# A change to a kernel

A Trainium2 kernel in raw Bass. Each change is traced through the code before it is run; then its result is given, and at the end why.

## The inputs

From the reference program:

~~~python
kernel_name = 'mk_hybrid_d2_jaxref_r4_2a8d07'
~~~

The reference program's inputs, by name, type and shape:

~~~text
L0_attn_a_x: float32 [2, 2048, 256]
L0_attn_a_W_in: float32 [256, 512]
L0_attn_a_W_xproj: float32 [256, 128]
L0_attn_a_W_dt: float32 [64, 256]
L0_attn_a_b_dt: float32 [256]
L0_attn_a_W_out: float32 [256, 256]
L0_attn_a_b_out: float32 [256]
L0_attn_a_W_res: float32 [256, 32]
L0_attn_a_A_log: float32 [16]
L0_attn_b_attn_W: float32 [256, 512]
L0_attn_b_attn_b: float32 [512]
L0_attn_b_freq_W: float32 [512, 64]
L0_attn_b_freq_b: float32 [64]
L0_attn_b_out_W: float32 [128, 256]
L0_attn_b_out_b: float32 [256]
L0_attn_b_proj_W: float32 [256, 256]
L0_attn_b_proj_b: float32 [256]
L0_attn_b_identity: float32 [256]
L0_ffn_slot_init: float32 [64, 256]
L0_ffn_w1: float32 [512, 128]
L0_ffn_b1: float32 [128]
L0_ffn_w2: float32 [128, 64]
L0_ffn_b2: float32 [64]
L0_ffn_tau: float32 [1]
L0_ffn_Wih: float32 [768, 256]
L0_ffn_Whh: float32 [768, 256]
L0_ffn_bih: float32 [768]
L0_ffn_bhh: float32 [768]
L0_ffn_wq: float32 [256, 64]
L0_ffn_bq: float32 [64]
L0_ffn_wk: float32 [256, 64]
L0_ffn_bk: float32 [64]
L0_ffn_wv: float32 [256, 256]
L0_ffn_bv: float32 [256]
L0_ffn_ln_g: float32 [256]
L0_ffn_ln_b: float32 [256]
L0_ffn_wvp: float32 [256, 256]
L0_ffn_bvp: float32 [256]
L0_ffn_wo: float32 [256, 256]
L0_ffn_bo: float32 [256]
L1_attn_a_W_in: float32 [1024, 256]
L1_attn_a_conv_w: float32 [512, 4]
L1_attn_a_conv_b: float32 [512]
L1_attn_a_k_ssm: float32 [512, 1024]
L1_attn_a_D_skip: float32 [512]
L1_attn_a_W_out: float32 [256, 512]
L1_attn_b_Wq: float32 [256, 256]
L1_attn_b_Wk: float32 [256, 256]
L1_attn_b_Wv: float32 [256, 256]
L1_attn_b_Wo: float32 [256, 256]
L1_ffn_W1: float32 [1024, 256]
L1_ffn_b1: float32 [1024]
L1_ffn_W2: float32 [256, 1024]
L1_ffn_b2: float32 [256]
~~~

## The kernel

This version passes the check below. Parts that the changes do not touch are left out, as marked.

~~~python
import numpy as np
from contextlib import ExitStack
import concourse.bass as bass
from concourse import mybir
F32 = mybir.dt.float32
I32 = mybir.dt.int32
ACT = mybir.ActivationFunctionType
ALU = mybir.AluOpType
AX = mybir.AxisListType
P = 128
B, T, D = 2, 2048, 256
NT = B * T // P
TB = T // P
# ... lines 14 to 17 left out
class Phase:
    def __init__(self, nc, name):
        self.nc, self.name, self.stack, self.sems = nc, name, ExitStack(), []
# ... lines 21 to 27 left out
    def sb(self, name, shape, dt=F32):
        return self.stack.enter_context(self.nc.sbuf_tensor(f"{self.name}_{name}", shape, dt))
    def ps(self, name, shape):
        return self.stack.enter_context(self.nc.psum_tensor(f"{self.name}_{name}", shape, F32))
    def sem(self, name):
        self.sems.append(self.nc.alloc_semaphore(f"{self.name}_{name}"))
        return self.sems[-1]
def load_phase(nc, env):
    ins = env["ins"]
    with Phase(nc, "load") as ph:
        loaded = ph.sem("loaded")
# ... lines 39 to 139 left out
N, R = 16, 64
E = 4
# ... lines 142 to 148 left out
def scan_inputs_phase(nc, env):
    ins, xnT, table, gate = env["ins"], env["xnT"], env["table"], env["gate"]
# ... lines 151 to 153 left out
    with Phase(nc, "prep") as ph:
# ... lines 155 to 180 left out
        loaded, rep_done, zeroed, pad_done = ph.sem("loaded"), ph.sem("rep_done"), ph.sem("zeroed"), ph.sem("pad_done")
# ... lines 182 to 184 left out
        abs_done, exp_done, log_done = ph.sem("abs_done"), ph.sem("exp_done"), ph.sem("log_done")
# ... lines 186 to 189 left out
        with nc.Block() as block:
            @block.sync
            def _(sp):
# ... lines 193 to 198 left out
                for b in range(B):
                    sp.dma_start(scratch[b, T:T + PAD, :], zero[:, :]).then_inc(pad_done, 16)
# ... lines 201 to 208 left out
            def _(pool):
                nc.gpsimd.memset(table[:, T:T + PAD, :], 0.0).then_inc(zeroed, 1)
# ... lines 211 to 217 left out
                with pool.Fori(0, TURNS) as i:
                    pool.wait_ge(xz_done, i * B + 1)
                    for b in range(B):
                        nc.gpsimd.tensor_copy(xt[:, b, :, :], xnT[:, :, bass.ds(i * P + b * T, P)]).then_inc(xt_done, 1)
            @block.tensor
            def _(pe):
# ... lines 224 to 226 left out
                with pe.Fori(0, TURNS) as i:
# ... lines 228 to 246 left out
                    for b in range(B):
                        for q in range(6):
                            dst = (p_t0[b * N * E:(b + 1) * N * E, q, :] if q < 4 else p_t1[b * N * E:(b + 1) * N * E, q - 4, :])
# ... lines 250 to 260 left out
            def _(act):
# ... lines 262 to 264 left out
                with act.Fori(0, TURNS // 2) as pair:
                    for s in range(2):
# ... lines 267 to 285 left out
                        nc.scalar.activation(e[:, :], absx[:, :], ACT.Exp, scale=-1.0).then_inc(exp_done, 1)
                        act.wait_ge(exp_done, i + 1)
# ... lines 288 to 294 left out
            def _(dve):
                dve.sem_inc(dts_done, 2)
                with dve.Fori(0, TURNS // 2) as pair:
                    for s in range(2):
                        i = pair * 2 + s
                        dve.wait_ge(exp_done, i + 1)
# ... lines 301 to 338 left out
DVE_STEP = ["c0", "c1", "w0", "w1", "sq0", "sq1", "r2", "n2", "bx0", "bx1", "uw0", "uw1", "h0", "h1", "nh", "hp", "dot", "dl", "F", "s", "V"]
ACT_STEP = ["al", "l", "M", "ln2", "E", "rsq", "L1", "R", "th2", "l2", "mag", "lnh", "nsq", "lm", "lnn", "ru", "rs", "cm"]
PE_STEP = ["carrier", "y"]
STEPS = {"dve": (DVE_STEP, "h0"), "act": (ACT_STEP, "l2"), "pe": (PE_STEP, "carrier")}
def scan_phase(nc, env):
    ins, table, gate, gated = env["ins"], env["table"], env["gate"], env["xnT"]
# ... lines 345 to 350 left out
    with Phase(nc, "scan") as ph:
# ... lines 352 to 374 left out
        tab_in, mask_in, bx_first, al_first = ph.sem("tab_in"), ph.sem("mask_in"), ph.sem("bx_first"), ph.sem("al_first")
        y_out, left, cleared, taken = ph.sem("y_out"), ph.sem("left"), ph.sem("cleared"), ph.sem("taken")
        counts = [{who: ph.sem(f"{who}_steps{par}") for who in STEPS} for par in range(2)]
        DMAS = B * E
        def after(engine, who, name, par, k):
            if k < 0:
                par, k = 1 - par, CS - 1
            engine.wait_ge(counts[par][who], k * len(STEPS[who][0]) + STEPS[who][0].index(name) + 1)
        def before_step_0(engine, who):
            order, first = STEPS[who]
            engine.sem_inc(counts[1][who], FINAL[who] - (len(order) - order.index(first)))
# ... lines 386 to 390 left out
        with nc.Block() as block:
            @block.sync
            def _(sp):
# ... lines 394 to 399 left out
                def load(par, t0):
                    for b in range(B):
                        for e in range(E):
                            src = scratch[b, bass.ds(t0, CS), e * 2 * J:(e + 1) * 2 * J].unsqueeze(0).to_broadcast([N, CS, 2 * J])
                            dst = step_in[b * N * E + e:(b + 1) * N * E:E, par, :, :, :].rearrange("p t f j -> p t (f j)")
                            sp.dma_start(dst, src).then_inc(dma_in[par], 16)
                load(0, 0)
                sp.sem_inc(cleared, CLEARS)
                with sp.Fori(0, NCH // 2) as i:
                    for par in range(2):
# ... lines 410 to 413 left out
                        sp.sem_inc(taken, 1)
# ... lines 415 to 420 left out
            def _(pool):
# ... lines 422 to 424 left out
                def tables(par, t0, n):
                    nc.gpsimd.tensor_copy(tab[:, par, :, :], table[:, bass.ds(t0, CS), :]).then_inc(tab_in, 1)
                    pool.wait_ge(tab_in, n + 1)
                    pool.sem_inc(taken, 1)
                    nc.gpsimd.tensor_tensor(c_masked[:, par, :, :, :],
                                            tab[:, par, :, 4:6].unsqueeze(3).to_broadcast([P, CS, 2, 8]),
                                            y_mask[:, :].unsqueeze(1).unsqueeze(1).to_broadcast([P, CS, 2, 8]), ALU.mult).then_inc(mask_in, 1)
                tables(0, 0, 0)
                with pool.Fori(0, NCH // 2) as i:
                    for par in range(2):
                        n = i * 2 + par
                        pool.wait_ge(cleared, (n + 1) * CLEARS)
                        pool.sem_inc(taken, 1)
# ... lines 438 to 442 left out
            def _(pe):
# ... lines 444 to 459 left out
                with pe.Fori(0, NCH // 2) as i:
                    for par in range(2):
                        n = i * 2 + par
                        pe.wait_ge(cleared, (n + 1) * CLEARS)
                        pe.wait_ge(mask_in, n + 1)
                        pe.sem_inc(taken, 1)
# ... lines 466 to 479 left out
            def _(act):
# ... lines 481 to 487 left out
                def op(par, dst, src, func, **kw):
                    nc.scalar.activation(dst, src, func, **kw).then_inc(counts[par]["act"], 1)
# ... lines 490 to 513 left out
                with act.Fori(0, NCH // 2) as i:
                    for par in range(2):
                        n = i * 2 + par
                        act.wait_ge(cleared, (n + 1) * CLEARS)
                        act.sem_inc(taken, 1)
# ... lines 519 to 542 left out
            def _(dve):
# ... lines 544 to 589 left out
                with dve.Fori(0, NCH // 2) as i:
                    for par in range(2):
# ... lines 592 to 594 left out
                        dve.sem_inc(taken, 1)
                        for k in range(CS):
# ... lines 597 to 612 left out
                            if k == CS - 1:
                                dve.wait_ge(dma_in[nxt], ((n + 1) // 2 + 1) * (DMAS * 16))
                                dve.wait_ge(tab_in, n + 2)
                                dve.sem_inc(taken, 1)
# ... lines 617 to 629 left out
    ins, x, gated = env["ins"], env["x"], env["xnT"]
# ... lines 631 to 635 left out
        loaded, yt_done, o_done, added = ph.sem("loaded"), ph.sem("yt_done"), ph.sem("o_done"), ph.sem("added")
# ... lines 637 to 674 left out
SLOTS, TOPK = 64, 8
DQ, DH = D // 4, D // 2
NEG = -3.0e38
NEG_MASK = -1.0e30
class Chain:
    def __init__(self, sem, names):
        self.sem, self.names = sem, names.split()
    def after(self, engine, name):
        engine.wait_ge(self.sem, self.names.index(name) + 1)
    def before(self, engine, name):
        if self.names.index(name):
            engine.wait_ge(self.sem, self.names.index(name))
# ... lines 687 to 694 left out
def route_phase(nc, env, name):
    ins, xnT, xn, alphaT = env["ins"], env["xnT"], env["xn"], env["alphaT"]
    G = 4
    with Phase(nc, name) as ph:
# ... lines 699 to 725 left out
        loaded, filled, first = ph.sem("loaded"), ph.sem("filled"), ph.sem("first")
        h_done, gelu_done, l_done, logits_done = ph.sem("h_done"), ph.sem("gelu_done"), ph.sem("l_done"), ph.sem("logits_done")
        lg_done, top_done, neg_done, rest_done = ph.sem("lg_done"), ph.sem("top_done"), ph.sem("neg_done"), ph.sem("rest_done")
        ex_done, picked_done, inv_done, alpha_done = ph.sem("ex_done"), ph.sem("picked_done"), ph.sem("inv_done"), ph.sem("alpha_done")
        t_done, t_copied, sums_done = ph.sem("t_done"), ph.sem("t_copied"), ph.sem("sums_done")
        taken = ph.sem("taken")
        chain = Chain(first, "abs_tau tau mean mean_copied bias bias1")
        turns_a, turns_b = NT // G // 2, TB // G // 2
        with nc.Block() as block:
# ... lines 735 to 744 left out
            def _(pool):
                nc.gpsimd.memset(zeros[:, :], 0.0).then_inc(filled, 1)
                nc.gpsimd.memset(inv_slots[:, :], 1.0 / SLOTS).then_inc(filled, 1)
                for b in range(B):
                    with pool.Fori(0, turns_b) as i:
                        for s in range(2):
                            g0 = b * TB + (i * 2 + s) * G
                            pool.wait_ge(logits_done, b * (TB // G) + i * 2 + s + 3)
                            pool.wait_ge(picked_done, (b * (TB // G) + i * 2 + s + 1) * G)
                            nc.gpsimd.tensor_copy(lg[:, s, :, :], logits[:, bass.ds(g0, G), :]).then_inc(lg_done, 1)
            @block.tensor
            def _(pe):
# ... lines 757 to 768 left out
                with pe.Fori(0, turns_a) as i:
# ... lines 770 to 776 left out
                    for s in range(2):
# ... lines 778 to 780 left out
                        for g in range(G):
                            dst = p_l[s][:, g * SLOTS:(g + 1) * SLOTS]
# ... lines 783 to 785 left out
                for b in range(B):
                    nc.tensor.matmul(p_s[b][0:SLOTS, 0:D + 1], zeros[:, 0:SLOTS], zeros[:, :], start=True, stop=False)
                    with pe.Fori(0, turns_b) as i:
                        for s in range(2):
# ... lines 790 to 796 left out
                            pe.sem_inc(taken, 1)
                            for g in range(G):
                                last = nc.tensor.transpose(p_t[s][0:SLOTS, g * P:(g + 1) * P], alpha[:, s, g, :], env["ident"][:, :])
# ... lines 800 to 832 left out
            def _(dve):
                chain.after(dve, "abs_tau")
                nc.vector.tensor_scalar(abs_tau[:, :], abs_tau[:, :], 0.1, None, ALU.add).then_inc(inv_done, 1)
                dve.wait_ge(inv_done, 1)
# ... lines 837 to 846 left out
                for b in range(B):
                    with dve.Fori(0, turns_b) as i:
                        for s in range(2):
                            n = b * (TB // G) + i * 2 + s
                            dve.wait_ge(lg_done, n + 1)
                            dve.sem_inc(taken, 1)
# ... lines 853 to 864 left out
                            nc.vector.reciprocal(inv[:, s, :], total[:, s, :]).then_inc(inv_done, 1)
                            dve.wait_ge(inv_done, n + 2)
# ... lines 867 to 871 left out
def slot_phase(nc, env, name):
    ins, slots, sums, values = env["ins"], env["slots"], env["slot_sums"], env["slot_values"]
    W = {"wihT": ("c_WihT", 3 * D), "whhT": ("c_WhhT", 3 * D), "wq": ("L0_ffn_wq", DQ), "wk": ("L0_ffn_wk", DQ),
         "wv": ("L0_ffn_wv", D), "wvp": ("L0_ffn_wvp", D), "wo": ("L0_ffn_wo", D)}
    with Phase(nc, name) as ph:
# ... lines 877 to 881 left out
        mask = ph.sb("mask", [P, P])
# ... lines 883 to 886 left out
        qT, kT, v = ph.sb("qT", [DQ, P]), ph.sb("kT", [DQ, P]), ph.sb("v", [P, D])
# ... lines 888 to 892 left out
        loaded, done, sub = ph.sem("loaded"), ph.sem("done"), ph.sem("sub")
# ... lines 894 to 896 left out
        with nc.Block() as block:
            @block.sync
            def _(sp):
# ... lines 900 to 910 left out
                sp.dma_start(mask[:, :], ins["c_slot_mask"]).then_inc(loaded, 16)
            @block.tensor
            def _(pe):
# ... lines 914 to 917 left out
                        last = nc.tensor.transpose(dst[:, k * P:(k + 1) * P], src[:, k * P:(k + 1) * P], env["ident"][:, :])
# ... lines 919 to 940 left out
                nc.tensor.matmul(p_a[:, 0:P], qT[:, :], kT[:, :], start=True, stop=True).then_inc(done, 1)
# ... lines 942 to 1004 left out
    ins, x, alphaT, values = env["ins"], env["x"], env["alphaT"], env["slot_values"]
# ... lines 1006 to 1009 left out
        loaded, filled, at_done, o_done, added = ph.sem("loaded"), ph.sem("filled"), ph.sem("at_done"), ph.sem("o_done"), ph.sem("added")
# ... lines 1011 to 1061 left out
LEAD = T // 2
EPS_MAX = 1e-6
GT = 512
# ... lines 1065 to 1069 left out
def mix_start_phase(nc, env):
    ins, xnT, parts, mix, mix_bias = env["ins"], env["xnT"], env["parts"], env["mix"], env["mix_bias"]
    with Phase(nc, "mix0") as ph:
# ... lines 1073 to 1085 left out
        loaded, first, filled = ph.sem("loaded"), ph.sem("first"), ph.sem("filled")
        q_done, q_copied, f_done, f_copied = ph.sem("q_done"), ph.sem("q_copied"), ph.sem("f_done"), ph.sem("f_copied")
        taken = ph.sem("taken")
        chain = Chain(first, "wide freq wT_p wT prod prod_copied lead bias_p bias_copied")
        DMAS = 4 + 3 * KD + 2 * KD + 2
        with nc.Block() as block:
            @block.sync
            def _(sp):
# ... lines 1094 to 1103 left out
                for half in range(2):
                    sp.dma_start(env["freq_bias"][half * NF:(half + 1) * NF, :], column(ins["L0_attn_b_freq_b"])).then_inc(loaded, 16)
# ... lines 1106 to 1119 left out
                    last = nc.tensor.transpose(p_a[:, k * P:(k + 1) * P], mix[:, k * P:(k + 1) * P], env["ident"][:, :])
# ... lines 1121 to 1147 left out
            def _(act):
# ... lines 1149 to 1157 left out
                for b in range(B):
                    with act.Fori(0, NG // B // 2) as i:
                        for s in range(2):
# ... lines 1161 to 1166 left out
                            act.sem_inc(taken, 1)
                            nc.scalar.activation(parts[:, 0, b, bass.ds((i * 2 + s) * GT + LEAD, GT)], p_f[s][:, :], ACT.Copy).then_inc(f_copied, 1)
def mix_levels_phase(nc, env):
    ins, parts, mix, mix_bias, q_out = env["ins"], env["parts"], env["mix"], env["mix_bias"], env["q_out"]
    GP = GT // P
    W = D + 2 * NF
    with Phase(nc, "mix") as ph:
        sel = ph.sb("sel", [P, 2, P])
        g = ph.sb("g", [P, 2, GT])
        turns, off, red, arg, sc = (ph.sb(n, [P, 2, GT]) for n in ("turns", "off", "red", "arg", "sc"))
# ... lines 1177 to 1182 left out
        loaded, taken = ph.sem("loaded"), ph.sem("taken")
        f_done, g_done, red_done, arg_done, sc_done = (ph.sem(n) for n in ("f_done", "g_done", "red_done", "arg_done", "sc_done"))
        z_done, zb_done, max_done, inv_done, scaled_done = (ph.sem(n) for n in ("z_done", "zb_done", "max_done", "inv_done", "scaled_done"))
        q_done, t_done, parts_done = ph.sem("q_done"), ph.sem("t_done"), ph.sem("parts_done")
        REDUCE = 4
        with nc.Block() as block:
# ... lines 1189 to 1193 left out
            def _(pe):
                def freqs(level, j, m):
# ... lines 1196 to 1198 left out
                    place = level % 2 * (B * (LEAD + T)) + start
                    pe.wait_ge(g_done, m + 1)
                    pe.wait_ge(parts_done, m + 1)
                    pe.sem_inc(taken, 1)
                    nc.tensor.matmul(p_f[slot][:, :], sel[:, 0, :], flat[:, bass.ds(LEAD + place - (1 << level), GT)], start=True, stop=False)
                    nc.tensor.matmul(p_f[slot][:, :], sel[:, 1, :], flat[:, bass.ds(LEAD + place, GT)], start=False, stop=True).then_inc(f_done, 1)
# ... lines 1205 to 1215 left out
                with pe.Fori(0, LEVELS) as level:
                    for j in range(NG):
# ... lines 1218 to 1223 left out
                        pe.sem_inc(taken, 1)
                        for k in range(GP):
                            last = nc.tensor.transpose(p_t[j % 2][:, k * P:(k + 1) * P], scaled[:, j % 2, k, :], env["ident"][:, :])
                        last.then_inc(t_done, 1)
            @block.scalar
            def _(act):
# ... lines 1230 to 1243 left out
                with act.Fori(0, LEVELS) as level:
                    for j in range(NG):
# ... lines 1246 to 1248 left out
                        act.wait_ge(inv_done, m + 1)
# ... lines 1250 to 1254 left out
                        act.sem_inc(taken, 1)
# ... lines 1256 to 1259 left out
            def _(pool):
                def clamp(j, m):
                    pool.wait_ge(red_done, m * REDUCE + REDUCE)
                    pool.sem_inc(taken, 1)
# ... lines 1264 to 1270 left out
            def _(dve):
                def reduce(j, m):
                    s = j % 2
                    dve.wait_ge(g_done, m + 3)
                    nc.vector.tensor_scalar(turns[:, s, :], g[:, s, :], 1.0 / (2.0 * np.pi), ROUND, ALU.mult, ALU.add).then_inc(red_done, 1)
                    dve.wait_ge(red_done, m * REDUCE + 1)
                    nc.vector.tensor_scalar(off[:, s, :], turns[:, s, :], ROUND, -TWO_PI_HI, ALU.subtract, ALU.mult).then_inc(red_done, 1)
                    dve.wait_ge(red_done, m * REDUCE + 2)
                    nc.vector.tensor_tensor(red[:, s, :], g[:, s, :], off[:, s, :], ALU.add).then_inc(red_done, 1)
                    dve.wait_ge(red_done, m * REDUCE + 3)
                    nc.vector.scalar_tensor_tensor(red[:, s, :], off[:, s, :], TWO_PI_LO / TWO_PI_HI, red[:, s, :], ALU.mult, ALU.add).then_inc(red_done, 1)
# ... lines 1282 to 1284 left out
                with dve.Fori(0, LEVELS) as level:
                    for j in range(NG):
# ... lines 1287 to 1294 left out
                        nc.vector.tensor_reduce(out=big[:, s, :], in_=zb[:, s, :, 0:D], axis=AX.X, op=ALU.max, apply_absolute_value=True).then_inc(max_done, 1)
                        dve.wait_ge(max_done, m * 2 + 1)
                        nc.vector.tensor_scalar(big[:, s, :], big[:, s, :], EPS_MAX, None, ALU.add).then_inc(max_done, 1)
                        dve.wait_ge(max_done, m * 2 + 2)
                        nc.vector.reciprocal(inv[:, s, :], big[:, s, :]).then_inc(inv_done, 1)
                        reduce(j + 2, m + 2)
def mix_output_phase(nc, env):
    ins, x, xnT, q_out = env["ins"], env["x"], env["xnT"], env["q_out"]
# ... lines 1303 to 1311 left out
        loaded, xt_done, v_done, y_done, t_done, yt_done, o_done, added = (
            ph.sem(n) for n in ("loaded", "xt_done", "v_done", "y_done", "t_done", "yt_done", "o_done", "added"))
# ... lines 1314 to 1344 left out
                            last = nc.tensor.matmul(p_t[s][:, k * P:(k + 1) * P], y[:, s, k * P:(k + 1) * P], env["ident"][:, :], start=True, stop=True)
# ... lines 1346 to 1392 left out
def ternary_phase(nc, env, name):
    ins, x, xnT = env["ins"], env["x"], env["xnT"]
    GP = GT // P
# ... lines 1396 to 1404 left out
        loaded, first = ph.sem("loaded"), ph.sem("first")
# ... lines 1406 to 1478 left out
NB = 256
BT = NB // P
BLOCKS = T // NB
# ... lines 1482 to 1485 left out
def long_filter_phase(nc, env):
    ins, spectra, forward = env["ins"], env["filter_spectra"], env["forward"]
    with Phase(nc, "filter") as ph:
# ... lines 1489 to 1492 left out
        loaded, skip_added, k_done, k_copied, summed = (ph.sem(n) for n in ("loaded", "skip_added", "k_done", "k_copied", "summed"))
        with nc.Block() as block:
# ... lines 1495 to 1521 left out
            def _(dve):
                dve.wait_ge(loaded, 64)
                nc.vector.tensor_tensor(taps[0:1, 0, :], taps[0:1, 0, :], skip[:, :], ALU.add).then_inc(skip_added, 1)
                for l in range(LAGS):
                    dve.wait_ge(k_copied, 4 * min(l + 1, KB))
                    for mt in range(2):
                        for c in range(2):
                            minus = (mt + c) % 2 == 0
                            dst, shifted = spectra[:, l, mt, c, :], k_spec[:, max(l - 1, 0), mt, 1 - c, :]
                            if l == 0:
                                nc.vector.tensor_copy(dst, k_spec[:, l, mt, c, :]).then_inc(summed, 1)
                            elif l == KB:
                                nc.vector.tensor_scalar(dst, shifted, -1.0 if minus else 1.0, None, ALU.mult).then_inc(summed, 1)
                            else:
                                nc.vector.tensor_tensor(dst, k_spec[:, l, mt, c, :], shifted, ALU.subtract if minus else ALU.add).then_inc(summed, 1)
def convolution_phase(nc, env):
    ins, x, xnT = env["ins"], env["x"], env["xnT"]
    G, forward, inverse = env["filter_spectra"], env["forward"], env["inverse"]
    STEPS = range(-1, BLOCKS + 2)
    HALO = TAPS - 1
    with Phase(nc, "conv") as ph:
# ... lines 1543 to 1555 left out
        loaded = ph.sem("loaded")
# ... lines 1557 to 1561 left out
        taken = ph.sem("taken")
# ... lines 1563 to 1567 left out
        BATCH_OPS = sum(2 * ops(i) for i in range(BLOCKS))
# ... lines 1569 to 1572 left out
        with nc.Block() as block:
# ... lines 1574 to 1622 left out
                                    last = nc.tensor.transpose(p_f[t][:, ct * P:(ct + 1) * P], u[:, ct, t * P:(t + 1) * P], env["ident"][:, :])
# ... lines 1624 to 1668 left out
            def multiply(engine, sem, b, i, mt, chans):
                m, n = b * BLOCKS + i, chans.stop - chans.start
                base = b * BATCH_OPS + ops_before(i, mt) + 1
                engine.wait_ge(f_copied, (m + 1) * 4 + 2 * mt + 2)
                for l in range(lags(i)):
                    if l != 1:
                        engine.wait_ge(sem, base + max(4 * l - 2, 0))
# ... lines 1676 to 1684 left out
                    engine.wait_ge(sem, base + 4 * l - 1)
                    engine.tensor_tensor(by_re[:, :, chans], by_re[:, :, chans], t_re[:, :, chans], ALU.add).then_inc(sem, 1)
                    engine.wait_ge(sem, base + 4 * l)
                    engine.tensor_tensor(by_im[:, :, chans], by_im[:, :, chans], t_im[:, :, chans], ALU.add).then_inc(sem, 1)
                engine.wait_ge(sem, base + 4 * lags(i) - 2)
# ... lines 1690 to 1693 left out
            def _(pool):
                pool.sem_inc(pw_p, 1)
                with pool.Fori(0, B) as b:
                    for i in STEPS:
                        m = b * BLOCKS + i
                        if inside(i + 1):
                            if i + 1 == 0:
                                pool.wait_ge(x_copied, m + 2)
                                pool.sem_inc(taken, 1)
                                nc.gpsimd.memset(xT[:, :, 0:HALO], 0.0).then_inc(halo_done, 1)
                            else:
                                pool.wait_ge(filtered, (m + 1) * (CT * HALO))
                                pool.sem_inc(taken, 1)
# ... lines 1707 to 1749 left out
HEADS, HD = 16, 16
THETA = 10000.0
PARTS = 3
HG = 4
GROUPS = B * HEADS // HG
TERMS = [(0, 0), (0, 1), (0, 2), (1, 0), (1, 1), (2, 0)]
ROWS = len(TERMS) * HD
VW = 32
BF16 = mybir.dt.bfloat16
def attention_inputs_phase(nc, env):
    ins, xnT, v, scratch = env["ins"], env["xnT"], env["v"], env["qk_scratch"]
    GP = GT // P
    UNITS = 4
    with Phase(nc, "qkv") as ph:
# ... lines 1764 to 1771 left out
        loaded, w_done, t_done, rot_done, part_done, rest_done = (
            ph.sem(n) for n in ("loaded", "w_done", "t_done", "rot_done", "part_done", "rest_done"))
        stored = [ph.sem(f"stored{s}") for s in range(2)]
        last_done, xt_done, v_done, v_copied, taken = (ph.sem(n) for n in ("last_done", "xt_done", "v_done", "v_copied", "taken"))
        GB = NG // B
        with nc.Block() as block:
            @block.sync
            def _(sp):
# ... lines 1780 to 1785 left out
                for b in range(B):
                    with sp.Fori(0, GB) as i:
                        for u in range(UNITS):
                            m = (b * GB + i) * UNITS + u
                            sp.wait_ge(last_done, m + 1)
                            dst = scratch[u // 2, b, :, u % 2 * P:(u % 2 + 1) * P, bass.ds(i * GT, GT)].rearrange("r p t -> p r t")
                            sp.dma_start(dst, parts[:, u % 2, :, :]).then_inc(stored[u % 2], 16)
# ... lines 1793 to 1795 left out
            def _(pool):
                pool.sem_inc(rest_done, 2)
                with pool.Fori(0, NG) as g:
                    for u in range(UNITS):
                        m, s = g * UNITS + u, u % 2
                        pool.wait_ge(v_done, m + 1)
                        pool.sem_inc(taken, 1)
# ... lines 1803 to 1840 left out
            def _(act):
                act.sem_inc(v_copied, 2)
                with act.Fori(0, NG) as g:
                    for u in range(UNITS):
                        m, s = g * UNITS + u, u % 2
                        act.wait_ge(rot_done, m + 1)
                        act.wait_ge(stored[s], (g * (UNITS // 2) + u // 2) * 16 + 16)
                        nc.scalar.activation(parts[:, s, 0, :], rot[:, s, :], ACT.Copy).then_inc(part_done, 1)
                        act.wait_ge(v_done, m + 3)
                        act.sem_inc(taken, 1)
                        nc.scalar.activation(v[:, bass.ds(m, 1), :].rearrange("p o d -> p (o d)"), p_v[s][:, 0:D], ACT.Copy).then_inc(v_copied, 1)
                        act.wait_ge(rest_done, m + 3)
                        nc.scalar.activation(parts[:, s, 1, :], rest[:, s, :], ACT.Copy).then_inc(part_done, 1)
def attention_phase(nc, env):
    ins, v, out, scratch = env["ins"], env["v"], env["attended"], env["qk_scratch"]
    CHUNKS = T // GT
    GP = GT // P
# ... lines 1858 to 1863 stand in the diff
    TOP_STEP = FIRST_STEP + -(-len(PIECES) // PER_STEP) + 1
    with Phase(nc, "attn") as ph:
        def half(name, shape):
# ... lines 1867 to 1874 stand in the diff
        top = ph.sb("top", [P, UNITS])
        top_rest = ph.sb("top_rest", [P, UNITS])
        top_parts = half("top_parts", [P, PARTS, UNITS])
        top_rows = half("top_rows", [UNITS, PARTS, P])
        o_sum = ph.sb("o_sum", [P, GT])
        inv = ph.sb("inv", [P, GP, HG])
        ps = ph.ps("ps", [P, 8, GT])
        loaded, filled, masked = ph.sem("loaded"), ph.sem("filled"), ph.sem("masked")
# ... lines 1883 to 1898 stand in the diff
                        for n, term in enumerate(TERMS):
                            src = scratch[w, bass.ds(b, 1), term[w], bass.ds(hg * (HG * HD), HG * HD), :] if not isinstance(it, int) else \
                                scratch[w, b:b + 1, term[w], hg * HG * HD:(hg + 1) * HG * HD, :]
                            sp.dma_start(dst[n * HD:(n + 1) * HD, :, :], src.rearrange("o (h d) t -> d (o h) t", d=HD)).then_inc(qk_in[s], 16)
                sp.sem_inc(top_in, 16)
                load(0, 0)
                load(1, 1)
                def move_rows(s, m):
                    sp.wait_ge(top_copied, m + 1)
                    for r in range(PARTS):
                        sp.dma_start(qT[s][ROWS + r:ROWS + r + 1, :, :].rearrange("o h t -> o (h t)"), top_rows[:, r, :]).then_inc(top_in, 16)
                move_rows(0, 0)
                with sp.Fori(0, GROUPS // 2) as i:
                    for s in range(2):
                        it = i * 2 + s
                        move_rows(1 - s, it + 1)
                        sp.wait_ge(pv_done, (it + 1) * len(STEPS) + 1)
                        load(s, (it + 2) % GROUPS)
                sp.wait_ge(top_in, (GROUPS + 1) * (PARTS * 16) + 16)
                for s in range(2):
                    sp.wait_ge(qk_in[s], (GROUPS // 2 + 1) * LOADS * 16)
            @block.gpsimd
            def _(pool):
                for s in range(2):
                    nc.gpsimd.memset(kT[s][ROWS:ROWS + PARTS, :, :], 1.0).then_inc(filled, 1)
                    pool.wait_ge(filled, s + 1)
                for s in range(2):
                    nc.gpsimd.memset(vs[s][:, :, :, HD:VW], 0.0).then_inc(filled, 1)
                pool.wait_ge(filled, 4)
                for s in range(2):
                    nc.gpsimd.memset(vs[s][:, :, :, HD:HD + 1], 1.0).then_inc(filled, 1)
                def copy_v(s, it):
                    b, hg = it // (GROUPS // B), it % (GROUPS // B)
# ... lines 1932 to 1949 stand in the diff
                    place = ps[:, TOP_BANK + u % 2, :]
# ... lines 1951 to 1964 stand in the diff
                        last = nc.tensor.matmul(ps[0:UNITS, TOP_BANK, r * P:(r + 1) * P], top_parts[:, r, :], ident[:, :], start=True, stop=True)
                    last.then_inc(top_t, 1)
                def scores(it, s, n, pair):
                    c, kt = STEPS[n]
                    off = max(kt - GP * c, 0) * P
                    pe.wait_ge(exp_done, it * PAIRS + 2 * n + pair + 1)
                    for hh in range(2):
                        h = 2 * pair + hh
# ... lines 1973 to 1990 stand in the diff
                        last = nc.tensor.matmul(ps[h * VW:(h + 1) * VW, SUM_BANK + c % 2, off:], vs[s][:, kt, h, :], pT[(2 * n + pair) % 4][:, h % 2, off:],
                                                start=(kt == 0), stop=(kt == GP * (c + 1) - 1))
                    if pair:
                        last.then_inc(pv_done, 1)
                def turned(it, c):
                    pe.wait_ge(o_copied, it * CHUNKS + c + 1)
                    for g in range(GP):
                        last = nc.tensor.transpose(ps[:, SUM_BANK + c % 2, g * P:(g + 1) * P], o_sum[:, g * P:(g + 1) * P], env["ident"][:, :])
                    last.then_inc(o_t, 1)
                pe.wait_ge(qk_in[0], LOADS * 16)
# ... lines 2001 to 2003 left out
                with pe.Fori(0, GROUPS // 2) as i:
                    for s in range(2):
# ... lines 2006 to 2008 left out
                        for n, (c, kt) in enumerate(STEPS):
# ... lines 2010 to 2013 left out
                            for pair in range(2):
                                scores(it, s, n, pair)
                                for u in pieces[1 * pair:1 + 1 * pair]:
                                    piece(it + 1, 1 - s, u)
                            for pair in range(2):
# ... lines 2019 to 2026 left out
                        for pair in range(2):
                            values(it, s, len(STEPS) - 1, pair)
                        turned(it, CHUNKS - 1)
            @block.scalar
            def _(act):
                nc.scalar.preload_act_table_set(EXP_LN)
                act.sem_inc(exp_done, 2)
                def copy_top(m):
                    act.wait_ge(top_t, m + 1)
                    act.wait_ge(top_in, m * (PARTS * 16) + 16)
                    nc.scalar.activation(top_rows[:, :, :], ps[0:UNITS, TOP_BANK, 0:PARTS * P].rearrange("p (r q) -> p r q", r=PARTS), ACT.Copy).then_inc(top_copied, 1)
                copy_top(0)
                with act.Fori(0, GROUPS // 2) as i:
                    for s in range(2):
                        it = i * 2 + s
                        for n, (c, kt) in enumerate(STEPS):
                            off = max(kt - GP * c, 0) * P
                            for pair in range(2):
                                r = 2 * n + pair
                                act.wait_ge(s_done, it * PAIRS + r + 1)
                                if n >= 2:
                                    act.wait_ge(pv_done, it * len(STEPS) + n)
                                nc.scalar.activation(pT[r % 4][:, :, off:], ps[:, 2 * pair:2 * pair + 2, off:], ACT.Exp).then_inc(exp_done, 1)
                            if n == TOP_STEP:
# ... lines 2051 to 2067 stand in the diff
                    dve.wait_ge(top_done, m * 5 + 1)
                    nc.vector.tensor_scalar(top_parts[:, 0, :], top[:, :], -1.0, None, ALU.mult).then_inc(top_done, 1)
                    dve.wait_ge(top_done, m * 5 + 2)
                    nc.vector.scalar_tensor_tensor(top_rest[:, :], top[:, :], -1.0, top_parts[:, 0, :], ALU.mult, ALU.subtract).then_inc(top_done, 1)
                    dve.wait_ge(top_done, m * 5 + 3)
                    nc.vector.tensor_copy(top_parts[:, 1, :], top_rest[:, :]).then_inc(top_done, 1)
                    dve.wait_ge(top_done, m * 5 + 4)
                    nc.vector.tensor_tensor(top_parts[:, 2, :], top_rest[:, :], top_parts[:, 1, :], ALU.subtract).then_inc(top_done, 1)
                def copy_sums(it, c):
                    steps = sum(GP * (k + 1) for k in range(c + 1))
                    dve.wait_ge(pv_done, it * len(STEPS) + steps + 1)
                    nc.vector.tensor_copy(o_sum[:, :], ps[:, SUM_BANK + c % 2, :]).then_inc(o_copied, 1)
                def divide(it, c):
                    b, hg = it // (GROUPS // B), it % (GROUPS // B)
                    turned = ps[:, SUM_BANK + c % 2, :].rearrange("p (g h w) -> p g h w", g=GP, h=HG)
                    dve.wait_ge(o_t, it * CHUNKS + c + 1)
                    nc.vector.reciprocal(inv[:, :, :], turned[:, :, :, HD]).then_inc(inv_done, 1)
                    dve.wait_ge(inv_done, it * CHUNKS + c + 1)
                    dst = out[:, bass.ds(b * TB + c * GP, GP), bass.ds(hg * (HG * HD), HG * HD)].rearrange("p g (h d) -> p g h d", d=HD)
                    nc.vector.tensor_tensor(dst, turned[:, :, :, 0:HD], inv[:, :, :].unsqueeze(3).to_broadcast([P, GP, HG, HD]), ALU.mult).then_inc(divided, 1)
# ... lines 2088 to 2090 left out
                with dve.Fori(0, GROUPS // 2) as i:
                    for s in range(2):
                        it = i * 2 + s
                        for n, (c, kt) in enumerate(STEPS):
# ... lines 2095 to 2105 left out
    ins, x, y = env["ins"], env["x"], env["attended"]
# ... lines 2107 to 2112 left out
        loaded, y_done, t_done, yt_done, o_done, added = (ph.sem(n) for n in ("loaded", "y_done", "t_done", "yt_done", "o_done", "added"))
# ... lines 2114 to 2141 left out
                            last = nc.tensor.matmul(p_t[s][:, k * P:(k + 1) * P], yt[:, s, k * P:(k + 1) * P], env["ident"][:, :], start=True, stop=True)
# ... lines 2143 to 2168 left out
def host_layout(**inputs):
    arrays = {n: np.ascontiguousarray(a) for n, a in inputs.items()}
    arrays["c_ident"] = np.eye(P, dtype=np.float32)
    p = np.arange(P)
    b, n, e = p // (N * E), p // E % N, p % E
    m = np.arange(8)
    arrays["c_y_mask"] = ((e[:, None] % 2 == m // 4) & (e[:, None] // 2 == m // 2 % 2) & (b[:, None] == m % 2)).astype(np.float32)
    arrays["c_mean"] = ((p[:, None] % 32) // E == np.arange(32) // E).astype(np.float32) / np.float32(D)
    phase = np.linspace(0.0, 2.0 * np.pi * (1.0 - 1.0 / N), N)[n]
    arrays["c_h_start"] = (H_START * np.stack([np.cos(phase), np.sin(phase)], -1)).astype(np.float32)
    arrays["c_WihT"] = np.ascontiguousarray(arrays["L0_ffn_Wih"].T)
    arrays["c_WhhT"] = np.ascontiguousarray(arrays["L0_ffn_Whh"].T)
    arrays["c_W1T"] = np.ascontiguousarray(arrays["L1_ffn_W1"].T)
    arrays["c_W2T"] = np.ascontiguousarray(arrays["L1_ffn_W2"].T)
    slot_batch = p // SLOTS
    arrays["c_slot_mask"] = np.where(slot_batch[:, None] == slot_batch[None, :], 0.0, NEG_MASK).astype(np.float32)
    arrays["c_kT"] = np.ascontiguousarray(arrays["L1_attn_a_k_ssm"].T)
    arrays["c_conv_W_inT"] = np.ascontiguousarray(arrays["L1_attn_a_W_in"].T)
    arrays["c_conv_W_outT"] = np.ascontiguousarray(arrays["L1_attn_a_W_out"].T)
    token, odd, half = np.arange(NB), np.arange(2), np.arange(NB // 2)
    angle = np.pi * (2 * (2 * half[None, None, :] + odd[None, :, None]) + 1) * token[:, None, None] / (2 * NB)
    waves = np.stack([np.cos(angle), -np.sin(angle)], 2)
    arrays["c_forward"] = np.ascontiguousarray(waves.reshape(BT, P, 2, 2, NB // 2).transpose(1, 0, 2, 3, 4).astype(np.float32))
    arrays["c_inverse"] = np.ascontiguousarray((waves / NB).transpose(3, 1, 2, 0).astype(np.float32))
    for w in ("Wq", "Wk", "Wv", "Wo"):
        arrays[f"c_{w}T"] = np.ascontiguousarray(arrays[f"L1_attn_b_{w}"].T)
    for w in ("Wq", "Wk"):
        arrays[f"c_{w}T_pair"] = np.ascontiguousarray(arrays[f"c_{w}T"].reshape(D, D // 2, 2)[:, :, ::-1].reshape(D, D))
    inv_freq = np.float32(THETA) ** (-np.arange(0, HD, 2, dtype=np.float32) / np.float32(HD))
# ... lines 2198 to 2205 stand in the diff
    same_freq = p[:, None] % NF == p[None, :] % NF
    arrays["c_part"] = np.stack([same_freq & (p[:, None] // NF == part) for part in range(2)]).astype(np.float32)
    return arrays
def program(nc, env):
    with ExitStack() as stack:
        for name, shape in (("x", [P, NT, D]), ("xnT", [P, KD, NT * P]), ("ident", [P, P]),
                            ("ln_eps", [P, 1]), ("ones", [P, P]), ("unit_bias", [P, 1])):
            env[name] = stack.enter_context(nc.sbuf_tensor(name, shape, F32))
        env["scratch"] = nc.dram_tensor("scan_scratch", (B, T + PAD, 2 * D), F32, kind="Internal").ap()
        env["qk_scratch"] = nc.dram_tensor("qk_scratch", (2, B, PARTS, D, T), BF16, kind="Internal").ap()
        phases = [load_phase, recurrence_layer, slot_layer("ffn1"), mixing_layer, slot_layer("ffn2"), convolution_layer,
# ... lines 2217 to 2219 left out
def kernel(**inputs):
# ... lines 2221 to 2223 left out
    arrays = host_layout(**inputs)
    ins = {name: nc.dram_tensor(name, a.shape, mybir.dt.from_np(a.dtype), kind="ExternalInput").ap() for name, a in arrays.items()}
    out = nc.dram_tensor("out", (B, T, D), F32, kind="ExternalOutput").ap()
    program(nc, {"ins": ins, "out": out})
    return run_bass_kernel_spmd(nc, [arrays], core_ids=[0]).results[0]["out"]
~~~

## The check

Each version is built for the chip and then run in the instruction-level simulator with its race detector on. The run must end, and the outputs must be finite and agree with the reference within bounds. A version can fail by a data race, a semaphore race, a deadlock, NaN or inf, wrong values, a read of memory that it has not written, or a refusal by the build. The simulator fills memory that was never written with NaN and refuses most reads of bytes that still belong to an earlier tile. The race detector takes semaphore waits and drains, with what follows from them, as order. Queue order serves between TensorE's matmuls and transposes, except in the row-tile case below; on another engine it does not order a compute instruction's write after an earlier compute instruction's read, whatever the distance. It also counts as data races, when nothing orders them, two engines on one PSUM bank and 32-partition quadrant, reads included; two matmuls from different row tiles of one tiling mode into one bank and quadrant; and two Pool instructions in which different Q7 cores both read or both write the same 16 partitions, the cores being counted from each operand's start partition. A wait on an engine's compute instruction covers its earlier compute instructions. Most reads of SBUF or PSUM bytes last written under another tensor's name are refused, padding included.

## Change 1, to the kernel above

~~~diff
--- before.py
+++ after.py
@@ -1858,6 +1858,8 @@
     UNITS = HG * TB
     STEPS = [(c, kt) for c in range(CHUNKS) for kt in range(GP * (c + 1))]
     PAIRS = 2 * len(STEPS)
+    DIAGONAL = [n for n, (c, kt) in enumerate(STEPS) if kt >= GP * c]
+    COPY_STEP = 5
     PIECES = [(h, j, n) for h in range(HG) for j in range(TB) for n in range(0, (j + 1) * P, GT)]
     FIRST_STEP, PER_STEP = 4, 5
     FOUND = {n: PIECES[(n - FIRST_STEP) * PER_STEP:(n - FIRST_STEP + 1) * PER_STEP] if n >= FIRST_STEP else [] for n in range(len(STEPS))}
@@ -1867,8 +1869,8 @@
             return ph.stack.enter_context(nc.sbuf_tensor(f"attn_{name}", shape, BF16))
         qT = [half(f"qT{s}", [ROWS + PARTS, HG, T]) for s in range(2)]
         kT = [half(f"kT{s}", [ROWS + PARTS, HG, T]) for s in range(2)]
-        ident, mask = half("ident", [P, P]), half("mask", [P, 2, P])
-        mask_in = ph.sb("mask_in", [P, 2, P])
+        ident = half("ident", [P, P])
+        later_keys, masked_scores = ph.sb("later_keys", [P, GT]), ph.sb("masked_scores", [P, 2, GT])
         vs = [ph.sb(f"vs{s}", [P, TB, HG, VW]) for s in range(2)]
         pT = [ph.sb(f"pT{k}", [P, 2, GT]) for k in range(4)]
         top_pieces = ph.sb("top_pieces", [P, UNITS, CHUNKS])
@@ -1883,16 +1885,15 @@
         qk_in = [ph.sem(f"qk_in{s}") for s in range(2)]
         v_in, score_done, max_done, top_done, top_t, top_copied, top_in = (
             ph.sem(n) for n in ("v_in", "score_done", "max_done", "top_done", "top_t", "top_copied", "top_in"))
-        s_done, exp_done, pv_done, o_copied, o_t, inv_done, divided = (
-            ph.sem(n) for n in ("s_done", "exp_done", "pv_done", "o_copied", "o_t", "inv_done", "divided"))
+        s_done, exp_done, causal_done, pv_done, o_copied, o_t, inv_done, divided = (
+            ph.sem(n) for n in ("s_done", "exp_done", "causal_done", "pv_done", "o_copied", "o_t", "inv_done", "divided"))
         taken = ph.sem("taken")
         TOP_BANK, SUM_BANK = 4, 6
         LOADS = 2 * len(TERMS)
         with nc.Block() as block:
             @block.sync
             def _(sp):
-                for k in range(2):
-                    sp.dma_start(mask_in[:, k, :], ins["c_causal"][k]).then_inc(loaded, 16)
+                sp.dma_start(later_keys[:, :], ins["c_later_keys"]).then_inc(loaded, 16)
                 def load(s, it):
                     b, hg = it // (GROUPS // B), it % (GROUPS // B)
                     for w, dst in enumerate((qT[s], kT[s])):
@@ -1932,18 +1933,27 @@
                     tiles = v[:, :, :].rearrange("p (b t) (g c) -> p b t g c", b=B, c=HG * HD)
                     src = tiles[:, b:b + 1, :, hg:hg + 1, :] if isinstance(it, int) else tiles[:, bass.ds(b, 1), :, bass.ds(hg, 1), :]
                     nc.gpsimd.tensor_copy(vs[s][:, :, :, 0:HD], src.rearrange("p b t g (h d) -> p (b t) (g h) d", d=HD)).then_inc(v_in, 1)
-                for s in range(2):
-                    copy_v(s, s)
+                def causal(it, n, pair):
+                    r, off = 2 * n + pair, (STEPS[n][1] - GP * STEPS[n][0]) * P
+                    pool.wait_ge(exp_done, it * PAIRS + r + 3)
+                    pool.sem_inc(taken, 1)
+                    block = pT[r % 4][:, :, off:off + P]
+                    nc.gpsimd.affine_select(block, block, [[0, 2], [1, P]], ALU.is_ge, 0.0, base=0, channel_multiplier=-1).then_inc(causal_done, 1)
+                copy_v(0, 0)
                 with pool.Fori(0, GROUPS // 2) as i:
                     for s in range(2):
                         it = i * 2 + s
-                        pool.wait_ge(pv_done, (it + 1) * len(STEPS) + 1)
-                        pool.sem_inc(taken, 1)
-                        copy_v(s, (it + 2) % GROUPS)
+                        for n in DIAGONAL:
+                            for pair in range(2):
+                                causal(it, n, pair)
+                            if n == DIAGONAL[COPY_STEP]:
+                                pool.wait_ge(pv_done, it * len(STEPS) + 1)
+                                pool.sem_inc(taken, 1)
+                                copy_v(1 - s, (it + 1) % GROUPS)
             @block.tensor
             def _(pe):
                 pe.wait_ge(filled, 6)
-                pe.wait_ge(masked, 2)
+                pe.wait_ge(masked, 1)
                 pe.sem_inc(pv_done, 1)
                 def piece(m, s, u):
                     h, j, n = PIECES[u]
@@ -1951,14 +1961,8 @@
                     q = qT[s][0:ROWS, h, j * P:(j + 1) * P]
                     if u >= 2 or not isinstance(m, int):
                         pe.wait_ge(max_done, m * len(PIECES) + u - 1)
-                    width = min(GT, j * P - n)
-                    if width > 0:
-                        last = nc.tensor.matmul(place[:, 0:width], q, kT[s][0:ROWS, h, n:n + width], start=True, stop=True)
-                    if width < GT:
-                        dst = place[:, j * P - n:(j + 1) * P - n]
-                        nc.tensor.matmul(dst, q, kT[s][0:ROWS, h, j * P:(j + 1) * P], start=True, stop=False)
-                        last = nc.tensor.matmul(dst, ident[:, :], mask[:, 0, :], start=False, stop=True)
-                    last.then_inc(score_done, 1)
+                    width = min(GT, (j + 1) * P - n)
+                    nc.tensor.matmul(place[:, 0:width], q, kT[s][0:ROWS, h, n:n + width], start=True, stop=True).then_inc(score_done, 1)
                 def top_transposed(m):
                     pe.wait_ge(top_done, (m + 1) * 5)
                     for r in range(PARTS):
@@ -1973,18 +1977,15 @@
                         dst = ps[:, 2 * pair + hh, :]
                         k = kT[s][:, h, kt * P:(kt + 1) * P]
                         q = qT[s][:, h, c * GT:(c + 1) * GT]
-                        if kt >= GP * c:
-                            nc.tensor.matmul(dst[:, off:off + P], k, q[:, off:off + P], start=True, stop=False)
-                            last = nc.tensor.matmul(dst[:, off:off + P], ident[:, :], mask[:, 1, :], start=False, stop=True)
-                            if off + P < GT:
-                                last = nc.tensor.matmul(dst[:, off + P:], k, q[:, off + P:], start=True, stop=True)
-                        else:
-                            last = nc.tensor.matmul(dst[:, :], k, q, start=True, stop=True)
+                        last = nc.tensor.matmul(dst[:, off:], k, q[:, off:], start=True, stop=True)
                     last.then_inc(s_done, 1)
                 def values(it, s, n, pair):
                     c, kt = STEPS[n]
                     off = max(kt - GP * c, 0) * P
-                    pe.wait_ge(exp_done, it * PAIRS + 2 * n + pair + 3)
+                    if n in DIAGONAL:
+                        pe.wait_ge(causal_done, it * (2 * len(DIAGONAL)) + 2 * DIAGONAL.index(n) + pair + 1)
+                    else:
+                        pe.wait_ge(exp_done, it * PAIRS + 2 * n + pair + 3)
                     if kt == 0 and pair == 0:
                         pe.wait_ge(divided, it * CHUNKS + c + 1)
                     for h in (2 * pair, 2 * pair + 1):
@@ -2051,17 +2052,22 @@
                                 copy_top(it + 1)
             @block.vector
             def _(dve):
-                dve.wait_ge(loaded, 32)
+                dve.wait_ge(loaded, 16)
                 nc.vector.tensor_copy(ident[:, :], env["ident"][:, :]).then_inc(masked, 1)
-                nc.vector.tensor_copy(mask[:, :, :], mask_in[:, :, :]).then_inc(masked, 1)
                 nc.vector.memset(top_pieces[:, :, :], -3e38).then_inc(masked, 1)
-                dve.wait_ge(masked, 3)
+                dve.wait_ge(masked, 2)
                 dve.sem_inc(divided, 2)
                 def maximum(m, u):
                     h, j, n = PIECES[u]
                     k = n // GT
                     dve.wait_ge(score_done, m * len(PIECES) + u + 1)
-                    nc.vector.tensor_reduce(out=top_pieces[:, h * TB + j, k:k + 1], in_=ps[:, TOP_BANK + u % 2, 0:min(GT, (j + 1) * P - n)], axis=AX.X, op=ALU.max).then_inc(max_done, 1)
+                    width, best = min(GT, (j + 1) * P - n), top_pieces[:, h * TB + j, k:k + 1]
+                    found = ps[:, TOP_BANK + u % 2, 0:width]
+                    if n + width == (j + 1) * P:
+                        dve.sem_inc(taken, 1)
+                        nc.vector.tensor_tensor_reduce(masked_scores[:, u % 2, 0:width], found, later_keys[:, GT - width:], 1.0, -3e38, ALU.add, ALU.max, best).then_inc(max_done, 1)
+                    else:
+                        nc.vector.tensor_reduce(out=best, in_=found, axis=AX.X, op=ALU.max).then_inc(max_done, 1)
                 def top_split(m):
                     dve.wait_ge(max_done, (m + 1) * len(PIECES))
                     nc.vector.tensor_reduce(out=top[:, :], in_=top_pieces[:, :, :], axis=AX.X, op=ALU.max).then_inc(top_done, 1)
@@ -2198,8 +2204,8 @@
     turn = np.arange(T, dtype=np.float32)[None, :] * inv_freq[p % HD // 2][:, None]
     arrays["c_cos"] = np.cos(turn).astype(np.float32)
     arrays["c_sin"] = (np.sin(turn) * np.where(p % 2 == 0, -1.0, 1.0)[:, None]).astype(np.float32)
-    later = p[None, :] > p[:, None]
-    arrays["c_causal"] = np.where(np.stack([later, later.T]), NEG_MASK, 0.0).astype(np.float32)
+    later = np.arange(GT)[None, :] > p[:, None] + GT - P
+    arrays["c_later_keys"] = np.where(later, NEG_MASK, 0.0).astype(np.float32)
     for name in RELAID:
         del arrays[name]
     arrays["c_half_pi"] = np.where(p < NF, 0.0, 0.5 * np.pi).astype(np.float32)[:, None]
~~~

### Trace

1. The diff in order.
- Constants: `DIAGONAL` and `COPY_STEP = 5` are added.
- SBUF: bf16 `mask` and fp32 `mask_in` go; fp32 `later_keys [P,512]` and `masked_scores [P,2,512]` come.
- Semaphore `causal_done` is added.
- SP: one load into `later_keys`, `loaded` +16.
- Pool: new `causal` on `pT`; `copy_v` moves to diagonal step 5 and to the other `vs` slot.
- PE: `masked` threshold 2 to 1; mask matmuls leave `piece` and `scores`; `values` waits on `causal_done` for diagonal steps.
- DVE: `loaded` 16, `masked` 2, `tensor_tensor_reduce` in `maximum`.
- Host: `c_later_keys` replaces `c_causal`.

2. Numbers. CHUNKS=4, GP=4, so STEPS has 4+8+12+16=40 entries and PAIRS=80. Diagonal steps are 0-3, 8-11, 20-23, 36-39, so `DIAGONAL` has 16 entries and `DIAGONAL[5]`=9. GROUPS=8. PIECES has 4*40=160 entries.

3. Does the load and start-up count agree? `loaded` receives 16 and DVE waits 16. `masked` receives the ident copy (+1), then the memset (+1). PE waits 1, DVE waits 2. Both increments come from DVE, whose queue the Trainium skill (PSUM page) calls strict FIFO, so value 1 means the ident copy. PE uses bf16 `ident` only in the printed `top_transposed` matmuls. `top_pieces` is touched only by DVE, behind its own wait of 2. Closed.

4. Is `causal` reading finished data? ACT seeds `exp_done` with 2, so exp number r of group `it` brings it to it*80+r+3, the very value in `pool.wait_ge(exp_done, it * PAIRS + r + 3)`. First: r=0, wait 3. Middle: it=3, n=20, pair 1, r=41, wait 284. Last: it=7, r=79, wait 642 = 2+640. Those match.

5. Does the select keep the right side? Scores have keys on partitions (`k` stationary) and queries along the free axis. The predicate is -p + x >= 0 over the 128 columns at `off`, equal for both heads by the `[0, 2]` dim. Kept entries have query >= key, the rest become 0.0. The old mask `later.T` suppressed p > x: the same triangle. Columns past `off+P` have later queries and need nothing. Operands are fp32 SBUF on Pool, start partition 0, so the cores touch their own partitions. The local name `block` is local to `causal` and does not disturb `@block.tensor`.

6. Does `values` wait for the right select? Pool issues 32 selects per group. `values` waits it*32+2*index+pair+1: n=0 gives 1; it=0, n=8, pair 0 gives 9; last, it=7, n=39, pair 1, gives 224+32=256. Pool's total is 8*32=256. The dropped `exp_done` wait is implied, since the select itself waited for that exp, which also wrote the columns past the block.

7. Can ACT overwrite a `pT` buffer while Pool edits it? For n>=2 ACT waits `pv_done` >= it*40+n; with the seed of 1 that means values through n-2 are complete, and those waited for their selects. For n=0,1 ACT waits `s_done` of scores issued on PE after the previous group's `values(39)`; matmuls complete in program order by the TensorE page of the Trainium skill. Buffers 2,3, last used by r=78,79, are therefore free. Closed.

8. Is `vs` safe under the new copy? In group `it` Pool waits `pv_done` >= it*40+1, all values of group it-1. It then writes `vs[1-s]`, last read in group it-1, while PE reads `vs[s]`. The contents are group it+1, read next. `copy_v(0, 0)` supplies group 0; it=0 at step 9 supplies group 1. `v_in` reaches 1 before group 0 and it+2 during group `it`. Columns HD:VW of both slots are still memset before, behind `filled` 6. PE's wait on `v_in` is in lines left out; a threshold of it+1 is met, and nothing printed asks for more.

9. Could Pool, ACT and PE form a cycle? PE issues scores(n) before values(n-1). Scores(n) need only exps of step n-1; exps of step n need values(n-2). Pool's select for n-1 needs only exp n-1. At step 9 Pool's extra wait concerns the previous group, already complete once group `it` runs. Its copy delays selects of step 10 but depends on nothing later. No cycle appears.

10. Is the maximum right? Queries are on partitions, keys on the free axis. A last piece has width w and takes `later_keys[:, 512-w:]`. Local column x in its last 128 maps to 384+(x-(w-128)), masked when x-(w-128) > p. For j=0, w=128: masks x>p. For j=5, n=512, w=256: columns 0-127 get 0, the rest the triangle. For j=15, n=1536, w=512: last 128 only. An earlier piece, such as j=5, n=0, ends at 512 <= 640 and needs no mask. -1e30 plus a score stays finite, the max starts at -3e38, and the diagonal entry is always present.

11. Is the new DVE instruction legal and ordered? One input is PSUM, the other SBUF; only a second PSUM tensor is forbidden. Output and `best` are fp32 SBUF, width <=512. Rewriting `masked_scores[:, u%2]`: maximum(u+2) waits for score u+2, whose PE issue waited `max_done` m*160+u+1, so maximum(u) is complete. At m=1, u=0 the wait is 159, covering u=158 of parity 0. `top_split` reads `top_pieces` and later DVE work sits behind `top_done` waits, so the next overwrite is ordered. `taken` has no printed waiter.

12. PSUM contents: `scores` writes `dst[:, off:]` in one matmul, at most 512 fp32 in one bank; ACT reads the same range. `piece` writes 0:width and DVE reads 0:width. Every `scores` and `piece` group is a single start/stop matmul, so accumulation bits do not matter there. The bank release waits remain.

13. Can exp of an unmasked later key overflow? It needs a score 88 above the row maximum. Scores are 16-term products of projections of normalised rows; the weights' scale is not printed, but that gap is unlikely. The select replaces rather than multiplies, so an inf would not reach the matmul.

14. Space. Old mask storage 512+1024 bytes, new 2048+4096: growth 4608. Attention tensors now: qT/kT 65536, vs 16384, pT 16384, the two new 6144, the others about 5056, total 109504. x, xnT and v add 98304, constants roughly 1.1 KiB: near 208900 against about 212,800. `attended` as a fourth 32 KiB tensor would have broken the old version too, so it must share storage; its allocation is left out. The total fits by about 4 KiB.

15. Weighing: no fault is found. The riskiest new access is Pool's in-place select on `pT` between ACT and PE, closed by `pe.wait_ge(causal_done, ...)` and the `pv_done` wait before reuse. Residual risk lies in the tight space, the builder's handling of the two new instructions, and the unseen `v_in` threshold. The forecast is a pass.

Verdict before the run: it passes the check (chance of passing: 78 in 100).

### Result

The version produced NaN or inf.

~~~text
NonfiniteError: dt.float32@attn_ps_set:[[4096, 128], [1, 1024]]_acted has 172 nonfinite elements, 0.1312255859375%
~~~

## Trying a fix

The message names an activation result from `attn_ps`: 128 partitions by 1024 contiguous elements, two full banks of one pair. 172 of 131072 is 0.131%. Only `act` reads two banks so, in `ACT.Exp`, with `off` = 0; of the diagonal steps that is n = 0, 8, 20 or 36. Change 1 removed `mask[:, 1, :]` from `scores`, while `maximum` still excludes later keys. A later key can exceed the row's `top` by more than about 88, so Exp gives inf before `causal` replaces it. Step 13 judged that gap unlikely. A repair must bound diagonal scores before Exp. Raising `top` could underflow every visible key. Since visible scores are at most 0 save rounding, ACT can form exp(-Relu(-s)), that is exp(min(s, 0)), with a wait between the two instructions. Other diagonal steps use the same printed line; other steps have no later key.

~~~diff
--- before.py
+++ after.py
@@ -1888,4 +1888,5 @@
         s_done, exp_done, causal_done, pv_done, o_copied, o_t, inv_done, divided = (
             ph.sem(n) for n in ("s_done", "exp_done", "causal_done", "pv_done", "o_copied", "o_t", "inv_done", "divided"))
+        bounded = ph.sem("bounded")
         taken = ph.sem("taken")
         TOP_BANK, SUM_BANK = 4, 6
@@ -2048,5 +2049,10 @@
                                 if n >= 2:
                                     act.wait_ge(pv_done, it * len(STEPS) + n)
-                                nc.scalar.activation(pT[r % 4][:, :, off:], ps[:, 2 * pair:2 * pair + 2, off:], ACT.Exp).then_inc(exp_done, 1)
+                                if n in DIAGONAL:
+                                    nc.scalar.activation(pT[r % 4][:, :, off:], ps[:, 2 * pair:2 * pair + 2, off:], ACT.Relu, scale=-1.0).then_inc(bounded, 1)
+                                    act.wait_ge(bounded, it * (2 * len(DIAGONAL)) + 2 * DIAGONAL.index(n) + pair + 1)
+                                    nc.scalar.activation(pT[r % 4][:, :, off:], pT[r % 4][:, :, off:], ACT.Exp, scale=-1.0).then_inc(exp_done, 1)
+                                else:
+                                    nc.scalar.activation(pT[r % 4][:, :, off:], ps[:, 2 * pair:2 * pair + 2, off:], ACT.Exp).then_inc(exp_done, 1)
                             if n == TOP_STEP:
                                 copy_top(it + 1)
~~~

Exp now takes at most 0 on every diagonal step, so no inf can arise, and visible weights change only by rounding. The buffer is free before Relu by the existing waits; `bounded` rises 32 a group to 256, and `exp_done` keeps its count. No SBUF is added, one semaphore is. Remaining risks are Relu in the preloaded table set, and the select, copy or `v_in` threshold that the early stop hid. A pass is the likelier outcome. Chance of passing: 79 in 100.

The patched version passed the check.

The run confirms that scores bounded by `Relu` before `Exp` pass, and shows no second fault; the patched version was not run on a chip. This cures the fault and keeps the select on Pool. It gives up a single activation per diagonal step and pair, adding a second one and a wait. The bound also covers columns past `off + P`, where only the block needs it. Another place is a mask added before `s_done`.

## Why change 1 failed

The deciding rule is the check's own: outputs must be finite, and "NaN or inf" fails a version; the message shows that this holds even for an intermediate result. Before the change, `mask[:, 1, :]` entered through `ident` with `start=False` before `s_done`, so ACT met about -1e30 at a later key and returned 0.

On a chip the overflow would likely arise too. If `affine_select` replaces rejected values, outputs might survive. This was not run.

The trace in hindsight. Step 13 met the cause and dismissed it. "that gap is unlikely" was a guess, since neither weights nor score range is printed, and the run went against it. "The select replaces rather than multiplies, so an inf would not reach the matmul" answered the wrong question: the check stopped at an activation result, before any final output.

The printed code gave the warning: the new `pool.wait_ge(exp_done, it * PAIRS + r + 3)` puts masking after the exponential. The first rows make it sharp: query 0 has a maximum over key 0 alone, yet its column is exponentiated for all 128 keys of the block. That settles that the subtracted maximum sets no bound on the later keys; the size of the gap depends on data.

Step 15's "no fault is found" was therefore false. It left this out of its residual risks and ranked the ordering of `pT` first. The recounted semaphore values in steps 3, 4 and 6 hold. The patched version also runs with the select and the `v_in` threshold that step 15 doubted.

To carry over. When a causal mask moves from before an exponential to after it, check that what reaches the exponential stays within its finite range at the masked entries too; if the subtracted maximum covers only allowed keys and nothing else bounds the rest, the intermediate can be inf even though a later select would discard it.
